# A change to a kernel

A Trainium2 kernel in raw Bass. Each change is traced through the code before it is run; then its result is given, and at the end why.

## The inputs

From the reference program:

~~~python
kernel_name = 'mk_cond_seq_d2_seqx_r4_787b85'
~~~

The reference program's inputs, by name, type and shape:

~~~text
x: float32 [2, 1024, 288]
cond_1152: float32 [2, 288]
L0_cond_W_qkv: float32 [288, 864]
L0_cond_b_qkv: float32 [864]
L0_cond_W_proj: float32 [288, 288]
L0_cond_b_proj: float32 [288]
L0_cond_W_fc1: float32 [288, 1152]
L0_cond_b_fc1: float32 [1152]
L0_cond_W_fc2: float32 [1152, 288]
L0_cond_b_fc2: float32 [288]
L0_cond_W_ada: float32 [288, 1728]
L0_cond_b_ada: float32 [1728]
L1_cond_w_adaln: float32 [288, 1728]
L1_cond_b_adaln: float32 [1728]
L1_cond_w_qkv: float32 [288, 864]
L1_cond_b_qkv: float32 [864]
L1_cond_w_proj: float32 [288, 288]
L1_cond_b_proj: float32 [288]
L1_cond_w_gate: float32 [288, 4]
L1_cond_w1: float32 [4, 288, 1152]
L1_cond_b1: float32 [4, 1152]
L1_cond_w2: float32 [4, 1152, 288]
L1_cond_b2: float32 [4, 288]
~~~

## The kernel

This version passes the check below. Parts that the changes do not touch are left out, as marked.

~~~python
from contextlib import ExitStack
import concourse.bass as bass
from concourse import mybir
ACT = mybir.ActivationFunctionType
ALU = mybir.AluOpType
AX_X = mybir.AxisListType.X
F32 = mybir.dt.float32
F32R = mybir.dt.float32r
BF16 = mybir.dt.bfloat16
ds = bass.ds
P = 128
B, SEQ, C, H = 2, 1024, 288, 16
D = C // H
FF = 4 * C
E = 4
TOKENS = B * SEQ
# ... lines 17 to 21 left out
BLK = 512
TPB = BLK // P
NBLK = TOKENS // BLK
HALVES = SEQ // BLK
EPS = 1e-6
SCALE = float(D) ** -0.5
HG = 4
GPB = H // HG
GROUPS = B * GPB
KT = SEQ // P
PARTS = ((0, 0), (1, 0), (0, 1))
STACK = len(PARTS) * REST
W_LO = slice(REST, 2 * REST)
H_LO = slice(2 * REST, STACK)
# ... lines 36 to 40 left out
Q_TERMS, K_TERMS = (0, 0, 1), (0, 1, 0)
ROWS = len(Q_TERMS) * D
LANES = P // 2
PAIRS = HG // 2
QK_HEADS = 2 * H
CHUNK_HEADS = P // D
QK_CHUNKS = -(-QK_HEADS // CHUNK_HEADS)
def chunk_rows(c):
    return min(CHUNK_HEADS, QK_HEADS - CHUNK_HEADS * c) * D
def chunk_pieces(c):
    heads = range(CHUNK_HEADS * c, min(CHUNK_HEADS * (c + 1), QK_HEADS))
    out = []
    for n in sorted({h // HG for h in heads}):
        own = [h for h in heads if h // HG == n]
        out.append(((own[0] - heads[0]) * D, len(own) * D, n // GPB, n % GPB, own[0] % HG * D))
# ... lines 56 to 65 left out
    def sb(name, shape, dt):
        return ctx.enter_context(nc.sbuf_tensor(f"{stage}_{name}", shape, dt))
# ... lines 68 to 71 left out
    @ctx.callback
    def _():
        nc.clear_and_free_semaphores(sems)
        nc.all_engine_barrier()
    def sem(name):
        sems.append(nc.alloc_semaphore(name=f"{stage}_{name}"))
        return sems[-1]
    return sb, banks, sem
def modulation(nc, T, x, cond, layers):
    with ExitStack() as ctx:
        sb, banks, sem = scopes(nc, ctx, "ada")
        CK = C // 3
        NK = C // CK
        NA = P // 32
        AW = 6 * C // NA
        cT = sb("cT", [CK, NK, B], F32)
# ... lines 88 to 93 stand in the diff
        acols = [sb(f"ada_cols{l}", [B, 4, CX], F32) for l in range(2)]
        ps = banks("ada", 2)
        psT = banks("adaT", 1)[0]
        psG = banks("gateP", 2 * B)
        cond_in = sem("cond_in")
        b_in = sem("b_in")
        w_in = [sem(f"w_in{l}") for l in range(2)]
        x_in = sem("x_in")
        ident0 = sem("ident0")
        ident_ready = sem("ident_ready")
        ones_ready = sem("ones_ready")
        silu_ready = sem("silu_ready")
        pick_ready = sem("pick_ready")
        sel_zero = sem("sel_zero")
        sel_ready = sem("sel_ready")
        rows_ready = sem("rows_ready")
# ... lines 110 to 122 left out
            for l in range(2):
                sp.dma_start(brow[l][:], row(layers[l].b_ada, B)).then_inc(b_in, 16)
            for l in range(2):
                sp.dma_start(w[l][:], layers[l].w_ada.rearrange("(k p) n -> p k n", p=CK)).then_inc(w_in[l], 16)
            sp.dma_start(T.X[:], x.rearrange("b (t p) c -> p (b t) c", p=P)).then_inc(x_in, 16)
            load_w_qkv(sp, T, layers[0], x_in)
            sp.wait_ge(x_in, 16 * (1 + CHUNK_LOADS))
        @block.gpsimd
        def _(pool):
            nc.gpsimd.memset(T.ident[:], 0.0).then_inc(ident0, 1)
            pool.wait_ge(ident0, 1)
            nc.gpsimd.affine_select(out=T.ident[:], in_=T.ident[:], compare_op=ALU.not_equal, fill=1.0, base=0,
                                    pattern=[[-1, P]], channel_multiplier=1).then_inc(ident_ready, 1)
            nc.gpsimd.memset(T.sel[:], 0.0).then_inc(sel_zero, 1)
            pool.wait_ge(sel_zero, 1)
            v = T.sel[:].rearrange("p (j d) -> p j d", j=HG)
# ... lines 139 to 144 stand in the diff
            nc.scalar.activation(sc[:], cT[:], ACT.Silu).then_inc(silu_ready, 1)
        @block.vector
        def _(dve):
            nc.vector.memset(ones[:], 1.0).then_inc(ones_ready, 1)
            dve.wait_ge(ones_ready, 1)
            dve.wait_ge(ident_ready, 1)
            for b in range(B):
                last = nc.vector.tensor_scalar(pick[:, b, :], ones[:], T.ident[0:B, b:b + 1], None, ALU.mult)
            last.then_inc(pick_ready, 1)
            dve.wait_ge(b_in, 32)
            for l in range(2):
                dve.wait_ge(rows_ready, l + 1)
                for n in range(NA):
                    last = nc.vector.tensor_tensor(arow[l][:, n * AW:(n + 1) * AW], ps[l][32 * n:32 * n + B, 0:AW],
                                                   brow[l][:, n * AW:(n + 1) * AW], ALU.add)
                last.then_inc(rows_out, 1)
                dve.wait_ge(rows_out, l + 1)
                for n, part in enumerate((0, 1, 3, 4)):
# ... lines 163 to 175 left out
                for j, (_, r) in enumerate(CHUNK):
# ... lines 177 to 180 left out
        def _(pe):
            pe.wait_ge(silu_ready, 1)
            def rows(l):
                pe.wait_ge(w_in[l], 16)
                for j in range(NK):
                    for n in range(NA):
                        last = nc.tensor.matmul(ps[l][32 * n:32 * n + B, 0:AW], sc[:, j, :], w[l][:, j, n * AW:(n + 1) * AW],
                                                start=(j == 0), stop=(j == NK - 1), tile_position=(0, 32 * n))
                last.then_inc(rows_ready, 1)
            for l in range(2):
                rows(l)
                pe.wait_ge(pick_ready, 1)
                pe.wait_ge(rows_out, l + 1)
                for g, part in enumerate((2, 5)):
# ... lines 195 to 203 left out
                for n in range(4):
                    for j, (c0, r) in enumerate(CHUNK):
# ... lines 206 to 211 left out
class Norm:
    def __init__(self, sb, sem):
# ... lines 214 to 220 left out
        self.h = sb("h_mod", [P, KC, BLK], F32)
# ... lines 222 to 233 left out
        last = nc.vector.bn_stats(N.stats[:, t, :], X[:, ds(i * TPB + t, 1), :].rearrange("p o c -> p (o c)"))
# ... lines 235 to 237 left out
        last = nc.vector.bn_aggr(N.mv[:, t, :], N.stats[:, t, :])
# ... lines 239 to 241 left out
def norm_scales(nc, dve, N, i):
    dve.wait_ge(N.std_ready, i + 1)
    nc.vector.reciprocal(N.rstd[:], N.std[:]).then_inc(N.steps, 1)
    dve.wait_ge(N.steps, i * 3 + 3)
    nc.vector.scalar_tensor_tensor(out=N.shift[:], in0=N.mv[:, :, 0], scalar=-1.0, in1=N.rstd[:],
                                   op0=ALU.mult, op1=ALU.mult).then_inc(N.shift_ready, 1)
def norm_apply(nc, act, N, X, i):
    act.wait_ge(N.shift_ready, i + 1)
    act.wait_ge(N.xt_ready, (i + 1) * KC)
    for t in range(TPB):
        x = X[:, ds(i * TPB + t, 1), :].rearrange("p o c -> p (o c)")
        last = nc.scalar.activation(N.xn[:, t, :], x, ACT.Identity, scale=N.rstd[:, t:t + 1], bias=N.shift[:, t:t + 1])
    last.then_inc(N.xn_ready, 1)
def norm_transposes(nc, pe, N, T, psT, i):
    pe.wait_ge(N.xn_ready, i + 1)
    for j, (c0, r) in enumerate(CHUNK):
        pe.wait_ge(N.h_ready, i * KC + j + 1)
        for t in range(TPB):
            at = slice(t * P, (t + 1) * P)
# ... lines 261 to 270 left out
def norm_modulate(nc, act, N, mod, which, psT, b, hT, i):
# ... lines 272 to 274 left out
    for j, (_, r) in enumerate(CHUNK):
        act.wait_ge(N.xt_ready, (i + 1) * KC + j + 1)
        act.wait_ge(N.parts_ready, i * KC + j + 1)
        nc.scalar.activation(N.h[0:r, j, :], psT[j][0:r, :], ACT.Identity, scale=mod[0:r, which + 1, j, b],
# ... lines 279 to 282 left out
def part_places(j):
    return ((HI + j, slice(0, P)), (LO + j, slice(0, P))) if j < FULL else ((STK, slice(0, STACK)), (STK, H_LO))
def norm_low(nc, dve, N, hT, i):
    for j in range(KC):
        (hi, _), (lo, rows) = part_places(j)
        dve.wait_ge(N.hi_ready, i * KC + j + 1)
        nc.vector.tensor_tensor(hT(lo, rows), N.h[rows, j, :], hT(hi, rows).bitcast(F32), ALU.subtract
# ... lines 290 to 292 left out
def split_weight(nc, eng, w, f32, whi, w_ready):
    for j, (_, r) in enumerate(CHUNK):
        hi, lo, part = (HI + j, LO + j, slice(0, P)) if j < FULL else (STK, STK, W_LO)
        nc.vector.tensor_copy(w[0:r, hi, :], f32[0:r, j, :]).then_inc(whi, 1)
        eng.wait_ge(whi, j + 1)
        nc.vector.tensor_tensor(w[part, lo, :], f32[part, j, :], w[part, hi, :].bitcast(F32), ALU.subtract
                                ).then_inc(w_ready, 1)
def over_blocks(eng, body):
    with eng.Fori(0, NBLK - 1) as i:
        body(i, True)
    body(NBLK - 1, False)
def entry(i):
    return slice(i // HALVES, i // HALVES + 1) if isinstance(i, int) else ds(i // HALVES, 1)
LOADS = 16 * 2 * (HALVES + 1) * len(Q_TERMS)
def load_group(eng, T, g, Q, K, sem):
    for i in range(2):
        for n, (q, k) in enumerate(zip(Q_TERMS, K_TERMS)):
            rows = slice(i * LANES + n * D, i * LANES + (n + 1) * D)
            heads = T.qk_scr[g].rearrange("w t (p i d) n -> w t i d p n", p=PAIRS, i=2)
            for half in range(HALVES):
# ... lines 313 to 321 stand in the diff
        sb, banks, sem = scopes(nc, ctx, f"qkv{l}")
        w = sb("wqkv_parts", [P, SLOT, 3 * C], F32R)
        bqk = sb("b_qk", [CHUNK_HEADS * D, QK_CHUNKS], F32)
        bv = sb("b_v", [P, C], F32)
        N = Norm(sb, sem)
        hT = sb("hT_parts", [P, SLOT, 2 * BLK], F32R)
        parts = [sb(f"qk_parts{c}", [CHUNK_HEADS * D, 2, BLK], F32R) for c in range(QK_CHUNKS)]
        psT = banks("xT", KC)
        psQ = banks("qk", QK_BANKS)
        psV = banks("v", 2)
        b_in = sem("b_in")
        whi_ready = sem("whi_ready")
        w_ready = sem("w_ready")
        v_filled = sem("v_filled")
        qk_ready = sem("qk_ready")
# ... lines 337 to 340 left out
        group_in = sem("first_group_in")
        stored = [sem(f"stored{c}") for c in range(QK_CHUNKS)]
        pieces = [len(chunk_pieces(c)) for c in range(QK_CHUNKS)]
        def hT_of(i):
            return lambda slot, rows: hT[rows, slot, ds(i % 2 * BLK, BLK)]
        block = ctx.enter_context(nc.Block())
        @block.sync
        def _(sp):
            for c in range(QK_CHUNKS):
                r = chunk_rows(c)
                c0 = c * CHUNK_HEADS * D
                sp.dma_start(bqk[0:r, c:c + 1], W.b_qkv[c0:c0 + r].rearrange("(p o) -> p o", o=1)).then_inc(b_in, 16)
            sp.dma_start(bv[:], row(W.b_qkv[2 * C:3 * C], P)).then_inc(b_in, 16)
            for b in range(B):
                with sp.Fori(0, HALVES) as half:
                    i = half + b * HALVES
                    for c in range(QK_CHUNKS):
                        sp.wait_ge(low_ready, i * QK_CHUNKS + c + 1)
                        for r0, r, qk, hg, off in chunk_pieces(c):
# ... lines 360 to 372 stand in the diff
        def _(pool):
# ... lines 374 to 382 stand in the diff
            for c in range(QK_CHUNKS):
                act.sem_inc(stored[c], 16 * pieces[c])
            norm_root(nc, act, N, 0)
            norm_apply(nc, act, N, T.X, 0)
            norm_modulate(nc, act, N, T.mod[l], 0, psT, entry(0), hT_of(0), 0)
            act.wait_ge(b_in, 16 * (QK_CHUNKS + 1))
            def body(i, more):
                if more:
                    norm_root(nc, act, N, i + 1)
                for c in range(QK_CHUNKS):
                    r = chunk_rows(c)
                    act.wait_ge(qk_ready, i * QK_CHUNKS + c + 1)
                    act.wait_ge(stored[c], (i + 1) * (16 * pieces[c]))
                    nc.scalar.activation(parts[c][0:r, 0, :], psQ[c % QK_BANKS][0:r, :], ACT.Identity,
                                         bias=bqk[0:r, c:c + 1]).then_inc(high_ready, 1)
# ... lines 398 to 403 left out
        def _(dve):
# ... lines 405 to 410 left out
            dve.wait_ge(b_in, 16 * (QK_CHUNKS + 1))
            def body(i, more):
                if more:
                    norm_variance(nc, dve, N, T.X, i + 1)
                for c in range(QK_CHUNKS):
                    r = chunk_rows(c)
                    dve.wait_ge(high_ready, i * QK_CHUNKS + c + 1)
                    nc.vector.scalar_tensor_tensor(out=parts[c][0:r, 1, :], in0=psQ[c % QK_BANKS][0:r, :],
                                                   scalar=bqk[0:r, c:c + 1], in1=parts[c][0:r, 0, :].bitcast(F32),
                                                   op0=ALU.add, op1=ALU.subtract
# ... lines 421 to 423 left out
                b, half = (i // HALVES, i % HALVES)
                for t in range(TPB):
                    dve.wait_ge(v_ready, i * TPB + t + 1)
                    dst = T.V[:, ds(b * GPB, GPB), ds(half * TPB + t, 1), :].rearrange(
                        "p g o (j d) -> p (g o) j d", j=HG)[:, :, :, 0:D]
                    nc.vector.tensor_tensor(dst, psV[t % 2][:, 0:C].rearrange("p (g j d) -> p g j d", g=GPB, j=HG),
                                            bv[:].rearrange("p (g j d) -> p g j d", g=GPB, j=HG),
# ... lines 431 to 435 left out
        def _(pe):
# ... lines 437 to 439 left out
            for i in range(NBLK):
                at = i % 2 * BLK
                for c in range(QK_CHUNKS):
                    r = chunk_rows(c)
                    c0 = c * CHUNK_HEADS * D
                    if c >= QK_BANKS:
                        pe.wait_ge(low_ready, i * QK_CHUNKS + c - QK_BANKS + 1)
                    for n, (ws, hs, rows) in enumerate(PASSES):
                        if c == 0 and n % len(PARTS) == 0:
                            pe.wait_ge(N.parts_ready, (i + 1) * KC + n // len(PARTS) + 1)
                        last = nc.tensor.matmul(psQ[c % QK_BANKS][0:r, :], w[0:rows, ws, c0:c0 + r], hT[0:rows, hs, at:at + BLK],
                                                start=(n == 0), stop=(n == len(PASSES) - 1))
                    last.then_inc(qk_ready, 1)
                if i + 1 < NBLK:
                    norm_transposes(nc, pe, N, T, psT, i + 1)
                for t in range(TPB):
                    pe.wait_ge(v_out, i * TPB + t + 1)
                    for n, (ws, hs, rows) in enumerate(PASSES):
                        last = nc.tensor.matmul(psV[t % 2][:, 0:C], hT[0:rows, hs, at + t * P:at + (t + 1) * P],
                                                w[0:rows, ws, 2 * C:3 * C], start=(n == 0), stop=(n == len(PASSES) - 1))
                    last.then_inc(v_ready, 1)
                pe.wait_ge(low_ready, i * QK_CHUNKS + QK_CHUNKS)
SLOTS = 3
SPANS = GROUPS * HALVES
STEPS = SPANS * KT
# ... lines 465 to 471 stand in the diff
    i, p, t = 1 - n % 2, n // 2 // TPB, n // 2 % TPB
    return span // HALVES, span % HALVES, i, p, t
# ... lines 474 to 479 stand in the diff
def span_behind(st, lag):
    span, rest = divmod(st - lag, KT)
    return span - 1 if rest == 0 and span > 0 else None
def ring_counts():
    n, maxima, turned, divided = 0, {}, {}, {}
    for q in range(UNITS + AHEAD):
        n += 1
        if q == UNITS - 1:
            maxima[0] = n
        if q == UNITS + 1:
            n += 1
            turned[0] = n
    for st in range(STEPS):
        for q in units_of(st):
            n += 1
            if q % UNITS == UNITS - 1:
                maxima[q // UNITS] = n
        if (span := span_turned(st)) is not None:
            n += 1
            turned[span] = n
        if (span := span_behind(st, SPREAD_LAG)) is not None:
            n += 1
            divided[span] = n
    divided[SPANS - 1] = n + 1
    return maxima, turned, divided
def attention_stage(nc, T, l, W):
    with ExitStack() as ctx:
        sb, banks, sem = scopes(nc, ctx, f"att{l}")
        QS = [T.QS0] + [sb(f"QS{s}", [P, HALVES, PAIRS, BLK], F32R) for s in range(1, SLOTS)]
        KS = [T.KS0] + [sb(f"KS{s}", [P, PAIRS, SEQ], F32R) for s in range(1, SLOTS)]
        PR = [sb(f"probs{s}", [P, HG, BLK], F32) for s in range(2)]
        negm = [sb(f"neg_max{half}", [P, UNITS], F32) for half in range(HALVES)]
# ... lines 512 to 523 stand in the diff
        exp_done = sem("exp_done")
        pv_done = sem("pv_done")
        ring_ready = sem("ring_ready")
        ring_read = sem("ring_read")
        mhi_ready = sem("mhi_ready")
        oz_ready = sem("oz_ready")
        rows_zero = sem("rows_zero")
# ... lines 531 to 539 stand in the diff
            def store_max(span):
                g, half = divmod(span, HALVES)
                sp.wait_ge(ring_read, turned[span])
                for i in range(2):
                    for e in range(2):
                        at = i * LANES + ROWS + e
                        sp.dma_start(QS[g % SLOTS][at:at + 1, half, :, :].bitcast(F32),
                                     mrow[i * UNITS // 2:(i + 1) * UNITS // 2, e, :].bitcast(F32)
                                     ).then_inc(m_loaded[half], 16)
            def turn_sums(span):
                g, half = divmod(span, HALVES)
                rows = slice(D, P, 32)
                sp.wait_ge(oz_ready, span + 1)
                sp.dma_start(sums[half][:], OZ[half][rows, :]).then_inc(sums_in[half], 16)
# ... lines 554 to 562 stand in the diff
                    h = g * HG + j
                    sp.dma_start(T.wp[32 * j:32 * j + D, 0, g, :], W.w_proj[h * D:(h + 1) * D, :]).then_inc(wp_in, 16)
            sp.dma_start(T.wp[D:D + 1, 0, 0, :], row(W.b_proj, 1)).then_inc(wp_in, 16)
            for span in range(SPANS):
                if span:
# ... lines 568 to 582 stand in the diff
                if g == SLOTS - 1:
                    pool.wait_ge(wp_in, 16 * (H + 1))
                    for b in reversed(range(B)):
                        nc.gpsimd.tensor_tensor(T.wp[:, b, :, :], T.wp[:, 0, :, :],
                                                T.gate[l][:, 0, b:b + 1, :].broadcast_to([P, GPB, C]), ALU.mult
                                                ).then_inc(wp_gated, 1)
            pool.wait_ge(wp_gated, B)
        @block.scalar
        def _(act):
            def finish(span):
                act.wait_ge(pv_done, (span + 1) * KT)
                if span >= HALVES:
                    act.wait_ge(ring_read, divided[span - HALVES])
                nc.scalar.activation(OZ[span % HALVES][:], psO[:], ACT.Copy).then_inc(oz_ready, 1)
# ... lines 597 to 605 stand in the diff
            finish(SPANS - 1)
        @block.vector
        def _(dve):
            ring = 0
            def reduce(q):
                nonlocal ring
                g, half, i, p, t = unit_at(q)
                c = i * UNITS // 2 + p * TPB + t
                dve.wait_ge(ring_ready, ring + 1)
                nc.vector.tensor_reduce(negm[half][:, c:c + 1], psM[ring % 2][:].rearrange("p a n -> p (a n)"),
                                        AX_X, ALU.max, negate=True).then_inc(ring_read, 1)
                ring += 1
            def rows_out(span):
                nonlocal ring
                turn = psM[ring % 2][0:UNITS, 0, 0:P]
                dve.wait_ge(ring_ready, ring + 1)
                if span:
                    dve.wait_ge(m_loaded[(span - 1) % HALVES], 64 * ((span - 1) // HALVES + 1))
                nc.vector.tensor_copy(mrow[:, 0, :], turn).then_inc(mhi_ready, 1)
                dve.wait_ge(mhi_ready, span + 1)
                last = nc.vector.tensor_tensor(mrow[:, 1, :], turn, mrow[:, 0, :].bitcast(F32), ALU.subtract)
                last.then_inc(ring_read, 1)
                ring += 1
# ... lines 629 to 635 stand in the diff
                dve.wait_ge(ring_ready, ring + 1)
# ... lines 637 to 642 stand in the diff
                    rows_out(0)
            for st in range(STEPS):
                for q in units_of(st):
                    reduce(q)
                if (span := span_turned(st)) is not None:
                    rows_out(span)
                if (span := span_behind(st, RECIP_LAG)) is not None:
# ... lines 650 to 657 stand in the diff
            def ring_free():
                if ring >= 2:
                    pe.wait_ge(ring_read, ring - 1)
            def max_half(q, keys):
                nonlocal ring
                g, half, i, p, t = unit_at(q)
                s = g % SLOTS
                if keys == 0:
                    if q % (HALVES * UNITS) == 0 and g:
                        pe.wait_ge(loaded[s], ((g - (0 if s else SLOTS)) // SLOTS + 1) * LOADS)
                    ring_free()
                rows = slice(i * LANES, i * LANES + ROWS)
                last = nc.tensor.matmul(psM[ring % 2][:, keys, :], QS[s][rows, half, p, t * P:(t + 1) * P],
                                        KS[s][rows, p, keys * BLK:(keys + 1) * BLK], start=True, stop=True)
                if keys == 1:
                    last.then_inc(ring_ready, 1)
                    ring += 1
            def turn(span):
                nonlocal ring
                ring_free()
                pe.wait_ge(ring_read, maxima[span])
                nc.tensor.transpose(psM[ring % 2][0:UNITS, 0, 0:P], negm[span % HALVES][:], T.ident[:]
                                    ).then_inc(ring_ready, 1)
                ring += 1
# ... lines 682 to 703 stand in the diff
                span, k = divmod(st, KT)
                g = span // HALVES
                if k == 0 and span:
                    pe.wait_ge(oz_ready, span)
                pe.wait_ge(exp_done, HG * (st + 1))
                for j in range(HG):
                    last = nc.tensor.matmul(psO[32 * j:32 * j + 32, :], T.V[:, g, k, 32 * j:32 * j + 32],
                                            PR[st % 2][:, j, :], start=(k == 0), stop=(k == KT - 1),
                                            tile_position=(0, 32 * j))
                last.then_inc(pv_done, 1)
# ... lines 714 to 720 stand in the diff
                    turn(0)
            for st in range(STEPS):
                units = list(units_of(st))
                score(st, 0)
                if units:
                    max_half(units[0], 0)
                score(st, 1)
                if units:
                    max_half(units[0], 1)
                score(st, 2)
                if units:
                    max_half(units[1], 0)
                score(st, 3)
                if units:
                    max_half(units[1], 1)
                if st:
                    weigh(st - 1)
                if (span := span_turned(st)) is not None:
                    turn(span)
# ... lines 740 to 746 stand in the diff
        self.w1_in, self.w2_in = sem("w1_in"), sem("w2_in")
        self.w1_split, self.w2_split = sem("w1_split"), sem("w2_split")
        self.hi_ready = sem("w_hi_ready")
def load_expert(sp, S, W, e, n):
    w2 = W.w2[e].rearrange("(f p) n -> p f n", p=P)
    for k in range(KC):
        if n * KC + k:
            sp.wait_ge(S.w1_split, n * KC + k + 1)
        if k < FULL:
            sp.dma_start(S.w1[:], W.w1[e, k * P:(k + 1) * P]).then_inc(S.w1_in, 16)
        else:
            for m in range(len(PARTS)):
                sp.dma_start(S.w1[m * REST:(m + 1) * REST], W.w1[e, FULL * P:C]).then_inc(S.w1_in, 16)
        if n * KC + k:
            sp.wait_ge(S.w2_split, n * KC + k + 1)
        sp.dma_start(S.w2[:], w2[:, 3 * k:3 * k + 3, :]).then_inc(S.w2_in, 16)
# ... lines 763 to 765 left out
def split_expert(nc, pool, S, w1, w2, n):
    for k, (_, r) in enumerate(CHUNK):
        hi, lo, part = (HI + k, LO + k, slice(0, P)) if k < FULL else (STK, STK, W_LO)
# ... lines 769 to 771 left out
        nc.gpsimd.tensor_tensor(w1[part, lo, :], S.w1[part], w1[part, hi, :].bitcast(F32), ALU.subtract
# ... lines 773 to 775 left out
        f = slice(3 * k, 3 * k + 3)
# ... lines 777 to 779 left out
        nc.gpsimd.tensor_tensor(w2[:, 1, f, :], S.w2[:], w2[:, 0, f, :].bitcast(F32), ALU.subtract
                                ).then_inc(S.w2_split, 1)
def project_stage(nc, T, l, W, moe):
    with ExitStack() as ctx:
        sb, banks, sem = scopes(nc, ctx, f"proj{l}")
        N = Norm(sb, sem)
        S = Staging(sb, sem)
# ... lines 787 to 803 left out
        if moe:
            wgs = sb("w_gate_f32", [P, KC, P], F32)
            wg = sb("w_gate_parts", [P, SLOT, P], F32R)
            lg = sb("logits_sb", [E, BLK], F32)
# ... lines 808 to 835 left out
        def _(act):
# ... lines 837 to 842 left out
            def body(i, before, more):
# ... lines 844 to 847 left out
                norm_modulate(nc, act, N, T.mod[l], 2, psT, entry(i),
                              lambda slot, rows: T.hT[rows, slot, ds(i * BLK, BLK)], i)
# ... lines 850 to 852 left out
            if moe:
                copy_logits(NBLK - 1)
                act.wait_ge(chain, 2)
                nc.scalar.activation(ex[:], ex[:], ACT.Exp).then_inc(ex_ready, 1)
        @block.vector
        def _(dve):
# ... lines 859 to 875 left out
            def body(i, before, more):
                if more:
                    update(i + 1)
                norm_low(nc, dve, N, lambda slot, rows: T.hT[rows, slot, ds(i * BLK, BLK)], i)
# ... lines 880 to 893 left out
            step(nc.vector.tensor_tensor(ex[:], LG[:], top[:].rearrange("p (t o) -> p t o", o=1).broadcast_to([P, TILES, E]),
                                         ALU.subtract))
            step(nc.vector.memset(rank[:], 0.0))
            for a in range(E):
                for c in range(a + 1, E):
                    step(nc.vector.tensor_tensor(cmp[:], LG[:, :, a], LG[:, :, c], ALU.is_ge))
                    step(nc.vector.tensor_tensor(rank[:, :, c], rank[:, :, c], cmp[:], ALU.add))
                    step(nc.vector.scalar_tensor_tensor(out=rank[:, :, a], in0=rank[:, :, a], scalar=1.0, in1=cmp[:],
                                                        op0=ALU.add, op1=ALU.subtract))
            step(nc.vector.tensor_scalar(rank[:], rank[:], 2.0, None, ALU.is_lt))
            dve.wait_ge(ex_ready, 1)
            step(nc.vector.tensor_tensor(ex[:], ex[:], rank[:], ALU.mult))
            step(nc.vector.reduce_sum(den[:], ex[:], AX_X))
            step(nc.vector.reciprocal(den[:], den[:]))
            step(nc.vector.tensor_tensor(T.cw[:], ex[:], den[:].rearrange("p (t o) -> p t o", o=1).broadcast_to([P, TILES, E]),
                                         ALU.mult))
        @block.tensor
        def _(pe):
            pe.sem_inc(N.xt_ready, KC)
            def project(i):
                b, half = divmod(i, HALVES)
                for t in range(TPB):
                    if i:
                        pe.wait_ge(added, (i - 1) * TPB + t + 1)
                    at = half * BLK + t * P
                    for g in range(GPB):
                        last = nc.tensor.matmul(psP[t][:, 0:C], T.O[:, b * GPB + g, at:at + P], T.wp[:, b, g, :],
                                                start=(g == 0), stop=(g == GPB - 1))
                    last.then_inc(proj_ready, 1)
            def logits(i):
# ... lines 924 to 928 left out
                for n, (ws, hs, rows) in enumerate(PASSES):
                    last = nc.tensor.matmul(psL[:], wg[0:rows, ws, :], T.hT[0:rows, hs, i * BLK:(i + 1) * BLK],
# ... lines 931 to 949 left out
def mlp_stage(nc, T, l, W, experts, following=None, out=None):
    with ExitStack() as ctx:
        sb, banks, sem = scopes(nc, ctx, f"mlp{l}")
# ... lines 953 to 957 left out
        def in_O(name, shape, dt):
            nonlocal taken
            n = shape[1] * (shape[2] if len(shape) == 3 else 1)
            ap = T.O[:].rearrange("p g n -> p (g n)")[:, taken:taken + n]
# ... lines 962 to 968 left out
        g32 = [in_O(f"gelu{n}", [P, BLK], F32) for n in range(RING)]
        upd = in_O("update", [P, TPB, C], F32)
        gb2 = in_O("gated_b2", [P, C], F32)
        hp = [sb(f"hidden_parts{n}", [P, 2, BLK], F32R) for n in range(RING)]
# ... lines 973 to 984 left out
        stored = sem("stored")
# ... lines 986 to 995 left out
        def _(sp):
# ... lines 997 to 1006 left out
            if out is not None:
                rows = out.rearrange("b (t p) c -> p (b t) c", p=P)
                for i in range(NBLK):
                    sp.wait_ge(steps, ((experts - 1) * NBLK + i) * 3 + 3)
                    sp.dma_start(rows[:, i * TPB:(i + 1) * TPB], T.X[:, i * TPB:(i + 1) * TPB]).then_inc(stored, 16)
                sp.wait_ge(stored, 16 * NBLK)
# ... lines 1013 to 1035 left out
        def _(dve):
            dve.sem_inc(parts_ready, RING)
            dve.sem_inc(y_read, TPB)
            def body(e, s, use):
                if experts > 1:
                    wait_alone(dve, bias_in[s], (use + 1) * 32, passed)
                with dve.Fori(0, NBLK) as i:
# ... lines 1043 to 1047 left out
                    for f in range(NF):
# ... lines 1049 to 1052 left out
                        nc.vector.tensor_tensor(hp[f % RING][:, 1, :], g32[f % RING][:],
                                                hp[f % RING][:, 0, :].bitcast(F32), ALU.subtract
                                                ).then_inc(parts_ready, 1)
                        if f == NF // 2:
                            nc.vector.tensor_tensor(gb2[:], gate, b2[s][:], ALU.mult).then_inc(steps, 1)
                            dve.wait_ge(steps, n * 3 + 1)
                            for t in range(TPB):
                                x = T.X[:, ds(i * TPB + t, 1), :].rearrange("p o c -> p (o c)")
                                last = nc.vector.scalar_tensor_tensor(out=x, in0=gb2[:], scalar=weight(t), in1=x,
                                                                      op0=ALU.mult, op1=ALU.add)
                            last.then_inc(steps, 1)
                    dve.wait_ge(used, n * NF + NF + RING)
                    for t in range(TPB):
                        nc.vector.scalar_tensor_tensor(out=upd[:, t, :], in0=psY[t][:, 0:C], scalar=weight(t), in1=gate,
                                                       op0=ALU.mult, op1=ALU.mult).then_inc(y_read, 1)
# ... lines 1068 to 1074 left out
        def _(pe):
            pe.sem_inc(used, RING)
            def body(e, s, use):
# ... lines 1078 to 1080 left out
                with pe.Fori(0, NBLK) as i:
                    blk = e * NBLK + i
                    def up(f):
                        pe.wait_ge(parts_ready, blk * NF + f + 1)
                        for n, (ws, hs, rows) in enumerate(PASSES):
                            last = nc.tensor.matmul(psH[f % RING][:], w1[s][0:rows, ws, f * P:(f + 1) * P],
                                                    T.hT[0:rows, hs, ds(i * BLK, BLK)],
                                                    start=(n == 0), stop=(n == len(PASSES) - 1))
                        last.then_inc(h_ready, 1)
                    def down(f):
                        pe.wait_ge(parts_ready, blk * NF + f + 1 + RING)
                        for t in range(TPB):
                            if f == 0:
                                pe.wait_ge(y_read, blk * TPB + t + 1)
                            for n, (wpart, hpart) in enumerate(PARTS):
# ... lines 1096 to 1113 left out
        self.w1, self.b1, self.w2, self.b2 = (A[prefix + n] for n in (w1, b1, w2, b2))
        if len(self.w1.shape) == 2:
            self.w1 = self.w1.rearrange("(o c) n -> o c n", o=1)
            self.b1 = self.b1.rearrange("(o c) -> o c", o=1)
            self.w2 = self.w2.rearrange("(o c) n -> o c n", o=1)
            self.b2 = self.b2.rearrange("(o c) -> o c", o=1)
def program(nc, A, out):
    layers = [Layer(A, "L0_cond_", "W_ada", "b_ada", "W_qkv", "W_proj", "W_fc1", "b_fc1", "W_fc2", "b_fc2"),
              Layer(A, "L1_cond_", "w_adaln", "b_adaln", "w_qkv", "w_proj", "w1", "b1", "w2", "b2")]
    layers[1].w_gate = A["L1_cond_w_gate"]
    with ExitStack() as ctx:
        sb = lambda name, shape, dt: ctx.enter_context(nc.sbuf_tensor(name, shape, dt))
        T = Shared()
        T.X = sb("X", [P, TILES, C], F32)
        T.ident = sb("ident", [P, P], F32)
        T.mod = [sb(f"mod{l}", [P, 4, KC, B], F32) for l in range(2)]
# ... lines 1130 to 1135 stand in the diff
        T.wp = sb("w_proj", [P, B, GPB, C], F32)
        modulation(nc, T, A["x"], A["cond_1152"], layers)
        for l, W in enumerate(layers):
# ... lines 1139 to 1145 stand in the diff
                attention_stage(nc, T, l, W)
            with ExitStack() as scope:
                T.hT = own(scope, "hT", [P, SLOT, TOKENS], F32R)
                T.w1 = [own(scope, "w1_parts", [P, SLOT, FF], F32R)]
                T.w2 = [own(scope, "w2_parts", [P, 2, NF, C], F32R)]
                T.b1 = [own(scope, "b1", [P, NF], F32)]
                T.b2 = [T.gate[0][:, 0, s, :] for s in range(2)] if l else [own(scope, "b2", [P, C], F32)]
                project_stage(nc, T, l, W, moe=(l == 1))
                if l == 0:
                    mlp_stage(nc, T, l, W, 1, following=layers[1])
                else:
                    mlp_stage(nc, T, l, W, E, out=out)
_INS = ['x', 'cond_1152', 'L0_cond_W_qkv', 'L0_cond_b_qkv', 'L0_cond_W_proj', 'L0_cond_b_proj', 'L0_cond_W_fc1',
        'L0_cond_b_fc1', 'L0_cond_W_fc2', 'L0_cond_b_fc2', 'L0_cond_W_ada', 'L0_cond_b_ada', 'L1_cond_w_adaln',
        'L1_cond_b_adaln', 'L1_cond_w_qkv', 'L1_cond_b_qkv', 'L1_cond_w_proj', 'L1_cond_b_proj', 'L1_cond_w_gate',
        'L1_cond_w1', 'L1_cond_b1', 'L1_cond_w2', 'L1_cond_b2']
def kernel(**inputs):
# ... lines 1163 to 1172 left out
    out = nc.dram_tensor("out_0_dram", (B, SEQ, C), F32, kind="ExternalOutput").ap()
# ... lines 1174 to 1176 left out
~~~

## The check

Each version is built for the chip and then run in the instruction-level simulator with its race detector on. The run must end, and the outputs must be finite and agree with the reference within bounds. A version can fail by a data race, a semaphore race, a deadlock, NaN or inf, wrong values, a read of memory that it has not written, or a refusal by the build. The simulator fills memory that was never written with NaN and refuses most reads of bytes that still belong to an earlier tile. The race detector takes semaphore waits and drains, with what follows from them, as order. Queue order serves between TensorE's matmuls and transposes, except in the row-tile case below; on another engine it does not order a compute instruction's write after an earlier compute instruction's read, whatever the distance. It also counts as data races, when nothing orders them, two engines on one PSUM bank and 32-partition quadrant, reads included; two matmuls from different row tiles of one tiling mode into one bank and quadrant; and two Pool instructions in which different Q7 cores both read or both write the same 16 partitions, the cores being counted from each operand's start partition. A wait on an engine's compute instruction covers its earlier compute instructions. Most reads of SBUF or PSUM bytes last written under another tensor's name are refused, padding included.

## Change 1, to the kernel above

~~~diff
--- before.py
+++ after.py
@@ -88,6 +88,7 @@
         sc = sb("sc", [CK, NK, B], F32)
         ones = sb("ones", [B, P], F32)
         pick = sb("pick_entry", [B, B, P], F32)
+        both = sb("both_rows", [P, P], F32)
         w = [sb(f"w_ada{l}", [CK, NK, 6 * C], F32) for l in range(2)]
         brow = [sb(f"b_ada_rows{l}", [B, 6 * C], F32) for l in range(2)]
         arow = [sb(f"ada_rows{l}", [B, 6 * C], F32) for l in range(2)]
@@ -139,6 +140,14 @@
             nc.gpsimd.affine_select(out=v, in_=v, compare_op=ALU.not_equal, fill=1.0, base=-D,
                                     pattern=[[-32, HG], [0, 32]], channel_multiplier=1).then_inc(sel_ready, 1)
             pool.wait_ge(sel_ready, 1)
+            nc.gpsimd.tensor_copy(both[:], T.sel[:]).then_inc(sel_ready, 1)
+            pool.wait_ge(sel_ready, 2)
+            v = both[:].rearrange("p (j d) -> p j d", j=HG)
+            nc.gpsimd.affine_select(out=v, in_=v, compare_op=ALU.not_equal, fill=1.0, base=-D - 1,
+                                    pattern=[[-32, HG], [0, 32]], channel_multiplier=1).then_inc(sel_ready, 1)
+            pool.wait_ge(sel_ready, 3)
+            nc.gpsimd.tensor_copy(T.sel_parts[:], both[:]).then_inc(sel_ready, 1)
+            pool.wait_ge(sel_ready, 4)
         @block.scalar
         def _(act):
             act.wait_ge(cond_in, 16 * B * NK)
@@ -313,9 +322,6 @@
                 eng.dma_start(Q[rows, half, :, :].bitcast(F32), heads[0, q, i, :, :, half * BLK:(half + 1) * BLK]
                               ).then_inc(sem, 16)
             eng.dma_start(K[rows, :, :].bitcast(F32), heads[1, k, i]).then_inc(sem, 16)
-def load_ones(sp, T, K, sem):
-    for i in range(2):
-        sp.dma_start(K[i * LANES + ROWS:i * LANES + ROWS + 2, :, :].bitcast(F32), T.ones_rows[:]).then_inc(sem, 16)
 QK_BANKS = 3
 def qkv_stage(nc, T, l, W):
     with ExitStack() as ctx:
@@ -360,13 +366,6 @@
                             dst = T.qk_scr[b * GPB + hg, qk, :, off:off + r, ds(half * BLK, BLK)]
                             sp.dma_start(dst.rearrange("t r n -> r t n"), parts[c][r0:r0 + r, :, :].bitcast(F32)
                                          ).then_inc(stored[c], 16)
-                if b == 0:
-                    for c in range(QK_CHUNKS):
-                        sp.wait_ge(stored[c], 16 * pieces[c] * (HALVES + 1))
-                    sp.wait_ge(v_filled, 4)
-                    load_ones(sp, T, T.KS0, group_in)
-                    load_group(sp, T, 0, T.QS0, T.KS0, group_in)
-            sp.wait_ge(group_in, LOADS + 32)
             for c in range(QK_CHUNKS):
                 sp.wait_ge(stored[c], 16 * pieces[c] * (NBLK + 1))
         @block.gpsimd
@@ -374,9 +373,13 @@
             v = T.V[:].rearrange("p g k (j d) -> p (g k j) d", j=HG)
             nc.gpsimd.memset(v[:, :, D:D + 1], 1.0).then_inc(v_filled, 1)
             nc.gpsimd.memset(v[:, :, D + 1:32], 0.0).then_inc(v_filled, 1)
-            nc.gpsimd.memset(T.ones_rows[:], 1.0).then_inc(v_filled, 1)
+            nc.gpsimd.memset(T.KS0[:].bitcast(F32), 1.0).then_inc(v_filled, 1)
             nc.gpsimd.memset(T.wp[:, 0, :, :], 0.0).then_inc(v_filled, 1)
             pool.wait_ge(v_filled, 4)
+            for c in range(QK_CHUNKS):
+                pool.wait_ge(stored[c], 16 * pieces[c] * (HALVES + 1))
+            load_group(pool, T, 0, T.QS0, T.KS0, group_in)
+            pool.wait_ge(group_in, LOADS)
         @block.scalar
         def _(act):
             act.sem_inc(N.h_ready, KC)
@@ -465,7 +468,6 @@
 UNITS = HG * TPB
 PER_STEP = UNITS // KT
 AHEAD = 6
-HEAD_ORDER = (0, 2, 1, 3)
 TURN_LEAD, COPY_LAG, RECIP_LAG, SPREAD_LAG = 3, 1, 3, 6
 def unit_at(q):
     span, n = divmod(q, UNITS)
@@ -474,6 +476,9 @@
 def units_of(st):
     first = UNITS + AHEAD + PER_STEP * st
     return range(first, min(first + PER_STEP, SPANS * UNITS))
+TAIL = next(st for st in range(STEPS) if not units_of(st))
+def head_order(st):
+    return (0, 2, 1, 3) if st < TAIL else (0, 1, 2, 3)
 def span_turned(st):
     span, rest = divmod(st + TURN_LEAD, KT)
     return span if rest == 0 and 0 < span < SPANS else None
@@ -512,12 +517,14 @@
         mrow = sb("neg_max_rows", [UNITS, 2, P], F32R)
         OZ = [sb(f"OZ{s}", [P, BLK], F32) for s in range(HALVES)]
         sums = [sb(f"sums{s}", [P, HG * BLK // P], F32) for s in range(HALVES)]
-        inv = [sb(f"inverse{s}", [P, HG * BLK // P], F32) for s in range(HALVES)]
-        RR = [sb(f"inverse_rows{s}", [P, BLK], F32) for s in range(HALVES)]
+        full = sb("inverse", [P, HG * BLK // P], F32)
+        inv = [sb(f"inverse_parts{s}", [P, 2, HG * BLK // P], F32R) for s in range(HALVES)]
+        RR = [sb(f"inverse_rows{s}", [P, BLK], F32R) for s in range(HALVES)]
+        last = sb("last_inverse", [P, BLK], F32)
         psS = banks("scores", 3)
         psM = banks("for_max", 2, 2)
         psO = banks("out", 1)[0]
-        ones_in = sem("ones_in")
+        ones_set = sem("ones_set")
         loaded = [sem(f"loaded{s}") for s in range(SLOTS)]
         m_loaded = [sem(f"m_loaded{half}") for half in range(HALVES)]
         scores_ready = sem("scores_ready")
@@ -531,9 +538,15 @@
         sums_in = [sem(f"sums_in{s}") for s in range(HALVES)]
         inv_ready = [sem(f"inv_ready{s}") for s in range(HALVES)]
         inv_in = [sem(f"inv_in{s}") for s in range(HALVES)]
+        inverted = sem("inverted")
+        last_inverse = sem("last_inverted")
         wp_in = sem("wp_in")
         wp_gated = sem("wp_gated")
         maxima, turned, divided = ring_counts()
+        def score_bank(st, n):
+            if st < TAIL or n < 3:
+                return psS[(HG * min(st, TAIL) + n) % 3][:]
+            return psM[st % 2][:, 1, :]
         block = ctx.enter_context(nc.Block())
         @block.sync
         def _(sp):
@@ -554,9 +567,9 @@
                 if g == 0:
                     sp.wait_ge(rows_zero, HALVES)
                 sp.wait_ge(inv_ready[half], g + 1)
-                sp.dma_start(RR[half][rows, :], inv[half][:]).then_inc(inv_in[half], 16)
-            for s in range(1, SLOTS):
-                load_ones(sp, T, KS[s], ones_in)
+                for e in range(2):
+                    sp.dma_start(RR[half][slice(D + e, P, 32), :].bitcast(F32), inv[half][:, e, :].bitcast(F32)
+                                 ).then_inc(inv_in[half], 16)
             store_max(0)
             for j in range(HG):
                 for g in range(GPB):
@@ -568,15 +581,19 @@
                     turn_sums(span - 1)
                 if span + 1 < SPANS:
                     store_max(span + 1)
-            turn_sums(SPANS - 1)
             for half in range(HALVES):
-                sp.wait_ge(inv_in[half], 16 * GROUPS)
+                sp.wait_ge(inv_in[half], 32 * (GROUPS - half))
             sp.wait_ge(wp_in, 16 * (H + 1))
         @block.gpsimd
         def _(pool):
+            for s in range(1, SLOTS):
+                nc.gpsimd.memset(KS[s][:].bitcast(F32), 1.0).then_inc(ones_set, 1)
             for half in range(HALVES):
-                nc.gpsimd.memset(RR[half][:], 0.0).then_inc(rows_zero, 1)
+                nc.gpsimd.memset(RR[half][:].bitcast(F32), 0.0).then_inc(rows_zero, 1)
+            pool.wait_ge(ones_set, SLOTS - 1)
             for g in range(1, GROUPS):
+                if g == SLOTS - 1:
+                    pool.wait_ge(m_loaded[0], 64)
                 if g >= SLOTS:
                     pool.wait_ge(scores_ready, (g - SLOTS + 1) * HALVES * KT * HG)
                 load_group(pool, T, g, QS[g % SLOTS], KS[g % SLOTS], loaded[g % SLOTS])
@@ -597,9 +614,9 @@
             for st in range(STEPS):
                 if st >= 2:
                     act.wait_ge(pv_done, st - 1)
-                for n, j in enumerate(HEAD_ORDER):
+                for n, j in enumerate(head_order(st)):
                     act.wait_ge(scores_ready, HG * st + n + 1)
-                    nc.scalar.activation(PR[st % 2][:, j, :], psS[(HG * st + n) % 3][:], ACT.Exp, scale=SCALE
+                    nc.scalar.activation(PR[st % 2][:, j, :], score_bank(st, n), ACT.Exp, scale=SCALE
                                          ).then_inc(exp_done, 1)
                     if n == 0 and (span := span_behind(st, COPY_LAG)) is not None:
                         finish(span)
@@ -629,7 +646,12 @@
             def recip(span):
                 g, half = divmod(span, HALVES)
                 dve.wait_ge(sums_in[half], 16 * g + 16)
-                nc.vector.reciprocal(inv[half][:], sums[half][:]).then_inc(inv_ready[half], 1)
+                nc.vector.reciprocal(full[:], sums[half][:]).then_inc(inverted, 1)
+                dve.wait_ge(inverted, 2 * span + 1)
+                nc.vector.tensor_copy(inv[half][:, 0, :], full[:]).then_inc(inverted, 1)
+                dve.wait_ge(inverted, 2 * span + 2)
+                nc.vector.tensor_tensor(inv[half][:, 1, :], full[:], inv[half][:, 0, :].bitcast(F32), ALU.subtract
+                                        ).then_inc(inv_ready[half], 1)
             def divide(span):
                 nonlocal ring
                 g, half = divmod(span, HALVES)
@@ -637,6 +659,13 @@
                 nc.vector.tensor_tensor(T.O[:, g, half * BLK:(half + 1) * BLK], OZ[half][:], psM[ring % 2][:, 0, :],
                                         ALU.mult).then_inc(ring_read, 1)
                 ring += 1
+            def last_divide(span):
+                g, half = divmod(span, HALVES)
+                dve.wait_ge(ring_ready, ring + 1)
+                nc.vector.reciprocal(last[:], psM[ring % 2][:, 0, :]).then_inc(last_inverse, 1)
+                dve.wait_ge(last_inverse, 1)
+                nc.vector.tensor_tensor(T.O[:, g, half * BLK:(half + 1) * BLK], OZ[half][:], last[:], ALU.mult
+                                        ).then_inc(ring_read, 1)
             for q in range(UNITS + AHEAD):
                 reduce(q)
                 if q == UNITS + 1:
@@ -650,8 +679,7 @@
                     recip(span)
                 if (span := span_behind(st, SPREAD_LAG)) is not None:
                     divide(span)
-            recip(SPANS - 1)
-            divide(SPANS - 1)
+            last_divide(SPANS - 1)
         @block.tensor
         def _(pe):
             ring = 0
@@ -682,22 +710,28 @@
             def spread(span):
                 nonlocal ring
                 g, half = divmod(span, HALVES)
-                pe.wait_ge(inv_in[half], 16 * g + 16)
+                pe.wait_ge(inv_in[half], 32 * g + 32)
                 ring_free()
-                nc.tensor.matmul(psM[ring % 2][:, 0, :], T.sel[:], RR[half][:], start=True, stop=True
+                nc.tensor.matmul(psM[ring % 2][:, 0, :], T.sel_parts[:], RR[half][:], start=True, stop=True
                                  ).then_inc(ring_ready, 1)
                 ring += 1
             def score(st, n):
                 span, k = divmod(st, KT)
                 g, half = divmod(span, HALVES)
-                j = HEAD_ORDER[n]
-                p, i = divmod(j, 2)
+                p, i = divmod(head_order(st)[n], 2)
                 if k == 0 and n == 0:
                     pe.wait_ge(m_loaded[half], 64 * g + 64)
-                if HG * st + n >= 3:
-                    pe.wait_ge(exp_done, HG * st + n - 2)
+                if st < TAIL or (st == TAIL and n < 3):
+                    if HG * st + n >= 3:
+                        pe.wait_ge(exp_done, HG * st + n - 2)
+                elif n < 3:
+                    pe.wait_ge(exp_done, HG * (st - 1) + n + 1)
+                elif st == TAIL:
+                    pe.wait_ge(ring_read, maxima[SPANS - 1])
+                elif st >= TAIL + 2:
+                    pe.wait_ge(exp_done, HG * (st - 1))
                 rows = slice(i * LANES, i * LANES + ROWS + 2)
-                nc.tensor.matmul(psS[(HG * st + n) % 3][:], KS[g % SLOTS][rows, p, k * P:(k + 1) * P],
+                nc.tensor.matmul(score_bank(st, n), KS[g % SLOTS][rows, p, k * P:(k + 1) * P],
                                  QS[g % SLOTS][rows, half, p, :], start=True, stop=True
                                  ).then_inc(scores_ready, 1)
             def weigh(st):
@@ -714,7 +748,6 @@
             def unit(q):
                 max_half(q, 0)
                 max_half(q, 1)
-            pe.wait_ge(ones_in, 32 * (SLOTS - 1))
             for q in range(UNITS + AHEAD):
                 unit(q)
                 if q == UNITS + 1:
@@ -740,7 +773,10 @@
                 if (span := span_behind(st, SPREAD_LAG)) is not None:
                     spread(span)
             weigh(STEPS - 1)
-            spread(SPANS - 1)
+            pe.wait_ge(oz_ready, SPANS)
+            ring_free()
+            nc.tensor.matmul(psM[ring % 2][:, 0, :], T.sel[:], OZ[HALVES - 1][:], start=True, stop=True
+                             ).then_inc(ring_ready, 1)
 class Staging:
     def __init__(self, sb, sem):
         self.w1, self.w2 = sb("w1_f32", [P, FF], F32), sb("w2_f32", [P, NF // KC, C], F32)
@@ -1130,6 +1166,7 @@
         T.gate = [sb(f"gate{l}", [P, 2, B, C], F32) for l in range(2)]
         T.cw = sb("expert_weights", [P, TILES, E], F32)
         T.sel = sb("sel", [P, P], F32)
+        T.sel_parts = sb("sel_parts", [P, P], F32R)
         T.qk_scr = nc.dram_tensor("qk_halves", (GROUPS, 2, 2, HG * D, SEQ), F32).ap()
         T.O = sb("heads_out", [P, GROUPS, SEQ], F32)
         T.w_qkv = T.O[:].rearrange("p g n -> p (g n)")[:, GROUPS * SEQ - KC * 3 * C:].rearrange("p (k n) -> p k n", k=KC)
@@ -1139,7 +1176,6 @@
             own = lambda scope, name, shape, dt: scope.enter_context(nc.sbuf_tensor(f"{name}{l}", shape, dt))
             with ExitStack() as scope:
                 T.V = own(scope, "V", [P, GROUPS, KT, HG * 32], F32)
-                T.ones_rows = own(scope, "ones_rows", [2, PAIRS, SEQ], F32)
                 T.QS0 = own(scope, "QS0_", [P, HALVES, PAIRS, BLK], F32R)
                 T.KS0 = own(scope, "KS0_", [P, PAIRS, SEQ], F32R)
                 qkv_stage(nc, T, l, W)
~~~

### Trace

1. Inventory of the diff.
   - Modulation: new `both` [P,P] F32. Pool builds `T.sel_parts`, with `sel_ready` running to 4.
   - `load_ones` is removed.
   - QKV sync: the `b == 0` load block and the `group_in` wait are removed.
   - QKV pool: memset of `T.KS0` replaces `ones_rows`; pool waits `stored`, then runs `load_group` and waits `group_in`.
   - `HEAD_ORDER` becomes `head_order(st)`, with a new `TAIL`.
   - Attention buffers: `full`, two-part F32R `inv`, F32R `RR`, `last`; semaphores `ones_set`, `inverted`, `last_inverse`.
   - `score_bank`: in the tail the fourth head goes to bank 1 of `psM`.
   - Sync: two DMAs into `RR` per `turn_sums`, the last `turn_sums` dropped.
   - Pool: memsets of `KS[1..2]`, a wait on `m_loaded[0]`.
   - DVE: three-instruction `recip`, and `last_divide`.
   - PE: `spread` with `sel_parts`, new score waits, final matmul on `OZ[1]`.
   - Globals: `sel_parts` added, `ones_rows` removed.

2. Constants: D=18, ROWS=54, KT=8, UNITS=16, GROUPS=8, SPANS=16, STEPS=128, PER_STEP=2, AHEAD=6. `units_of(st)` starts at 22+2·st and stops at 256. At st=116 it gives 254 and 255; at 117 it is empty. So TAIL=117 and HG·TAIL=468, a multiple of 3.

3. Selector. `T.sel` has ones at p=18+32j. `both` copies it after `sel_ready` 1, and `base=-D - 1` adds p=19+32j after `sel_ready` 2. The copy to `sel_parts` follows `sel_ready` 3, and pool waits 4. Each Pool read of an earlier Pool write therefore has a semaphore wait before it. The matrix then sums rows 18 and 19 of each band, matching `slice(D + e, P, 32)`.

4. QKV pool. Could `wait_ge(stored[c], 16 * pieces[c] * 3)` be met by stores of block 2, now that sync no longer stops after b=0? A block 2 store waits `low_ready`, which follows `high_ready`. ACT writes that part only after `stored[c]` reaches (2+1)·16·pieces. So the initial increment and blocks 0 and 1 have all arrived before any block 2 store is issued. The wait has one meaning, and group 0 reads finished DRAM rows.

5. `T.KS0` is filled with 1.0 under its own name, and `v_filled` still counts four memsets. Pool waits 4 before its DMAs overwrite rows 0..53 and 64..117. Rows 54, 55, 118 and 119 stay 1. `load_group` issues 2·3·(2+1)=18 DMAs, 288 counts, equal to LOADS=16·2·3·3. Attention pool already issues this same helper. The removed 32 belonged to `load_ones`.

6. Attention pool. Are the ones in `KS[1]` and `KS[2]` ordered before the loads and PE? Pool waits `ones_set` 2 before `load_group(1)`, and PE waits `loaded[s]` before first use. The removed `ones_in` wait protected nothing group 0 needs. The new `m_loaded[0]` wait for 64 needs `store_max(0)`, which depends on units 0..17 and the first turn, all group 0. `rows_out(1)` waits the same 64, so `store_max(2)` cannot supply it early. No cycle appears.

7. Scores, tail banks. At st=117, n=0 uses `psS[0]` and waits `exp_done` 466, the exp of index 465, which used bank 465%3=0. At 118, n=0 waits 469, the exp of 468 in bank 0. At 127, n=2 waits 507, index 506, step 126's n=2. All three ordinary banks are released correctly.

8. Fourth head, `psM[st % 2][:, 1, :]`. Last users of these banks are max units, read by DVE. At 117 n=3, PE waits `ring_read` for `maxima[15]`, set at q=255 in step 116. That covers both ring slots, so step 118 needs no wait of its own. At 119, `exp_done` ≥ 4·118=472 covers step 117's n=3; at 127, 504 covers step 125.
   Does a ring item still touch bank 1? After 116 come turn(15) at 117, spread(13) at 118, spread(14) at 126 and the final matmul, all in index 0. The two indices are separate 2 KiB banks, as BLK floats fill one. DVE and ACT therefore do not share a bank.

9. Row tiles. `(0, 1, 2, 3)` alternates start rows 0 and 64 between consecutive matmuls, which go to different banks. Reuse of any bank waits through ACT. ACT and PE use the same `head_order(st)`, so `PR` index j holds head j.

10. Tail deadlock. Before 117 DVE needs recip(13) at 115, whose sums come from finish(13) at ACT step 113. At 121, finish(14) needs `pv_done` 120, from weigh(119) on PE step 120; score(121,3) needs only `exp_done` 480, step 119. Score(120,0) needs `store_max(15)`, after turn(15) and turn_sums(13), both available. The chain advances.

11. `recip`. `inverted` rises by two per span, 0..14, matching 2·span+1 and +2. Can the next reciprocal overwrite `full` before the earlier subtraction reads it? DVE queue order is not enough. The subtraction raises `inv_ready`; sync waits it and sends two DMAs; PE waits 32·g+32; the matmul raises `ring_ready`; DVE `divide` waits that at st=8k+6, before the next recip at 8k+11. The same path frees `inv` and `RR`. The subtraction reads the rounded high part after its wait.

12. `RR` is zeroed before the first DMA by `rows_zero`, so its remaining rows are finite zeros. Final sync waits: half 0 has 8·32=256, half 1 has 7·32=224, exactly 32·(GROUPS−half).

13. Last span. `finish(15)` raises `oz_ready` to 16 after weigh(127); PE waits 16, then multiplies F32 `T.sel` by `OZ[1]`. Rows D hold the sums, so every output row is positive. DVE waits `ring_ready`, reciprocates, waits `last_inverse`, then multiplies. `finish(15)` waits `divided[13]`, from step 118, so `OZ[1]` is free. Skipping recip(15) and turn_sums(15) leaves no waiter. `last` in `rows_out`, `max_half` and `weigh` is local, so `last_divide` sees the buffer.

14. Legality. PE operands are SBUF and outputs PSUM; Pool touches only SBUF; `spread` has F32R on both sides. The memsets through `.bitcast(F32)` feed F32R matmuls with exact 1.0 and 0.0; the Trainium skill does not say whether the builder objects. Space: both attention-side scopes lose 8192 bytes for `ones_rows` and gain about 2.7 KiB in attention. `sel_parts` adds 512 bytes everywhere; the MLP buffers are partly left out, so that total cannot be formed.

15. Weighing. No ordering or value fault was found. The riskiest new access is the fourth-head score in bank 1 of `psM`, closed by `pe.wait_ge(ring_read, maxima[SPANS - 1])` and later `pe.wait_ge(exp_done, HG * (st - 1))`. The residual risk is a build refusal over the bitcast memsets or 512 bytes in the MLP. The forecast is that the version passes.

Verdict before the run: it passes the check (chance of passing: 82 in 100).

### Result

The version passed the check. It also gave the right result on a Trainium2 chip.

## Why change 1 passed

A near version failed with a data race:

~~~text
PsumBankConflict: PSUM bank conflict (core 0): PE WRITE(att0_scores0) and the earlier Activation READ(att0_scores0) both use PSUM bank 0, partitions 0-31, and nothing orders them: the earlier instruction is Activation instruction #67 and engine PE is only synchronized with Activation instructions through #66.
Prior Instruction I-1652 : ACT Activation out=[dt.float32@att0_probs0_set+256:[[2048, 128], [1, 256]]] in=[dt.float32@att0_scores0_set+256:[[512, 128], [1, 256]], 0, 0.23570226039551584, 0] func=ActivationFunctionType.Exp  update:S[att0_exp_done]++1
[cut]
~~~

From that version to this one (the hunks that bear on the fault; 12 others are left out):

~~~diff
--- before.py
+++ after.py
@@ -469,9 +478,6 @@
     return range(first, min(first + PER_STEP, SPANS * UNITS))
 TAIL = next(st for st in range(STEPS) if not units_of(st))
-HALF = BLK // 2
 def head_order(st):
     return (0, 2, 1, 3) if st < TAIL else (0, 1, 2, 3)
-def exps_done(st, n):
-    return HG * st + min(st, TAIL) + n + 1 + (st < TAIL)
 def span_turned(st):
     span, rest = divmod(st + TURN_LEAD, KT)
@@ -606,10 +617,6 @@
                 for n, j in enumerate(head_order(st)):
                     act.wait_ge(scores_ready, HG * st + n + 1)
-                    pr, ps = PR[st % 2][:, j, :], score_bank(st, n)
-                    if n == 0 and st < TAIL:
-                        nc.scalar.activation(pr[:, 0:HALF], ps[:, 0:HALF], ACT.Exp, scale=SCALE).then_inc(exp_done, 1)
-                        nc.scalar.activation(pr[:, HALF:BLK], ps[:, HALF:BLK], ACT.Exp, scale=SCALE).then_inc(exp_done, 1)
-                    else:
-                        nc.scalar.activation(pr, ps, ACT.Exp, scale=SCALE).then_inc(exp_done, 1)
+                    nc.scalar.activation(PR[st % 2][:, j, :], score_bank(st, n), ACT.Exp, scale=SCALE
+                                         ).then_inc(exp_done, 1)
                     if n == 0 and (span := span_behind(st, COPY_LAG)) is not None:
                         finish(span)
@@ -710,22 +722,17 @@
                 if k == 0 and n == 0:
                     pe.wait_ge(m_loaded[half], 64 * g + 64)
-                rows = slice(i * LANES, i * LANES + ROWS + 2)
-                keys, q = KS[g % SLOTS][rows, p, k * P:(k + 1) * P], QS[g % SLOTS][rows, half, p, :]
-                ps = score_bank(st, n)
-                if st < TAIL and n == 3:
-                    pe.wait_ge(exp_done, exps_done(st, 0) - 1)
-                    nc.tensor.matmul(ps[:, 0:HALF], keys, q[:, 0:HALF], start=True, stop=True)
-                    pe.wait_ge(exp_done, exps_done(st, 0))
-                    nc.tensor.matmul(ps[:, HALF:BLK], keys, q[:, HALF:BLK], start=True, stop=True).then_inc(scores_ready, 1)
-                    return
-                if st <= TAIL and n < 3 and st:
-                    pe.wait_ge(exp_done, exps_done(st - 1, n + 1))
-                elif st > TAIL and n < 3:
-                    pe.wait_ge(exp_done, exps_done(st - 1, n))
+                if st < TAIL or (st == TAIL and n < 3):
+                    if HG * st + n >= 3:
+                        pe.wait_ge(exp_done, HG * st + n - 2)
+                elif n < 3:
+                    pe.wait_ge(exp_done, HG * (st - 1) + n + 1)
                 elif st == TAIL:
                     pe.wait_ge(ring_read, maxima[SPANS - 1])
-                elif st > TAIL + 1:
-                    pe.wait_ge(exp_done, exps_done(st - 2, 3))
-                nc.tensor.matmul(ps, keys, q, start=True, stop=True).then_inc(scores_ready, 1)
+                elif st >= TAIL + 2:
+                    pe.wait_ge(exp_done, HG * (st - 1))
+                rows = slice(i * LANES, i * LANES + ROWS + 2)
+                nc.tensor.matmul(score_bank(st, n), KS[g % SLOTS][rows, p, k * P:(k + 1) * P],
+                                 QS[g % SLOTS][rows, half, p, :], start=True, stop=True
+                                 ).then_inc(scores_ready, 1)
             def weigh(st):
                 span, k = divmod(st, KT)
~~~

The easiest place to break is reuse of a `psS` bank. Three banks serve four heads, so while `st < TAIL` the head with n=3 returns to the bank of n=0 in the same step. In this version one `ACT.Exp` reads a whole bank and raises `exp_done` once. PE then waits `pe.wait_ge(exp_done, HG * st + n - 2)`, which is 4·st+1 for n=3, so that whole read has finished.

The near version split the n=0 exp into two halves. It let PE write `ps[:, 0:HALF]` after `exps_done(st, 0) - 1`, when only the first exp half was done. The message names Activation #67 reading `att0_scores0` from element 256, the second half, while PE is synchronized only through #66. The PE write is not printed, but is likely the matmul into `ps[:, 0:HALF]`.

The deciding rule is in the check's text and the message: two engines on one bank and quadrant must be ordered. The Trainium skill's PSUM page says disjoint columns of a bank still collide. In the tail the fourth head goes to bank 1 of `psM`, guarded by `ring_read`, then by `HG * (st - 1)`.

The trace in hindsight. The forecast was right. Steps 7 and 8 decided it: they check bank release against full exp counts, and 466, 469, 507, 472 and 504 recount correctly. Step 7 samples only the tail; the same formula gives 4·st+1 for n=3 earlier.

Step 9 is false in "Reuse of any bank waits through ACT". The first tail score into bank 1 of `psM`, st=117 n=3, waits `ring_read` for `maxima[SPANS - 1]`, which DVE raises, as step 8 itself says.

Step 14 left two doubts, the F32 memsets through `.bitcast(F32)` and the MLP space that rested on left-out lines. The build accepted both.

To carry over. When a change splits a PSUM read into column halves, or reassigns score banks, check that each writer waits for every earlier read of the whole bank and quadrant, not only of the columns it overwrites.
